# A change to a kernel

A Trainium2 kernel in raw Bass. Each change is traced through the code before it is run; then its result is given, and at the end why.

## The inputs

From the reference program:

~~~python
kernel_name = 'mk_gnn_ffn_d2_gnn_r16_ad7b88'
~~~

The reference program's inputs, by name, type and shape:

~~~text
x: float32 [6250, 256]
src: int32 [100000]
dst: int32 [100000]
edge_weight: float32 [100000]
L0_gnn_W: float32 [256, 256]
L0_gnn_bias: float32 [256]
L0_gnn_gamma: float32 [256]
L0_gnn_beta: float32 [256]
L0_ffn_attention_mask: float32 [8, 1, 1, 256]
L0_ffn_wr: float32 [256, 1]
L0_ffn_br: float32 [1]
L0_ffn_w1: float32 [256, 1024]
L0_ffn_b1: float32 [1024]
L0_ffn_w2: float32 [1024, 256]
L0_ffn_b2: float32 [256]
L1_gnn_W1: float32 [256, 256]
L1_gnn_b1: float32 [256]
L1_gnn_W2: float32 [256, 256]
L1_gnn_b2: float32 [256]
L1_gnn_eps: float32 [1]
L1_gnn_offset: float32 [256]
L1_gnn_scale: float32 [256]
L1_ffn_Wr: float32 [256, 8]
L1_ffn_br: float32 [8]
L1_ffn_ln_g: float32 [8, 256]
L1_ffn_ln_b: float32 [8, 256]
L1_ffn_W1: float32 [8, 256, 1024]
L1_ffn_b1: float32 [8, 1024]
L1_ffn_W2: float32 [8, 1024, 256]
L1_ffn_b2: float32 [8, 256]
~~~

## The kernel

This version passes the check below. Parts that the changes do not touch are left out, as marked.

~~~python
from contextlib import ExitStack, contextmanager
import concourse.bass as bass
from concourse import mybir
ALU = mybir.AluOpType
ACT = mybir.ActivationFunctionType
AX = mybir.AxisListType
F32 = mybir.dt.float32
I32 = mybir.dt.int32
U32 = mybir.dt.uint32
F32R = mybir.dt.float32r
BF16 = mybir.dt.bfloat16
P = 128
D = 256
KD = D // P
N = 6250
NT = -(-N // P)
NLAST = N - (NT - 1) * P
E = 100000
EP = 125
EJ = E // EP
GC = 20
NG = EJ // GC
EG = 5
BLK = 6 * GC
NBLK = -(-EJ // BLK)
RUN = 8
TP, TB = 50, 25
RUNS_D = -(-(GC * EP + NT * (RUN - 1)) // (RUN * P))
SLOT_C = RUNS_D * RUN
BIG = 8192
CHUNKS = -(-(E + NT * (RUN - 1)) // P)
SLOTS = CHUNKS + NT - 1
TRASH = P * CHUNKS
RECORDS = TRASH + RUNS_D * P * RUN
GB = 16
# ... lines 36 to 41 stand in the diff
GROUPS = NT // GROUP
TOPK = max(1, int(0.5 * N)) - 1
NE = 8
HM = 1024
MT = 2 * P
UNITS = -(-NT // 2)
MTILES = (2 * NT * P + NE * (MT - 1)) // MT
SC = MTILES * MT // P
# ... lines 50 to 56 stand in the diff
assert RUN == 8 and P == 128 and RUNS_D <= 4 and NG <= P and NG % EG == 0 and NT <= TP == 2 * TB and NBLK <= 7 and BLK <= P
class Steps:
    def __init__(self, engine, sem):
        self.engine, self.sem, self.base, self.n = engine, sem, 0, 0
    def __call__(self, instruction):
        self.n += 1
        instruction.then_inc(self.sem, 1)
        self.engine.wait_ge(self.sem, self.base + self.n)
    @contextmanager
    def loop(self, first, last, per):
        start = self.base + self.n
        with self.engine.Fori(first, last) as i:
            self.base, self.n = (i - first) * per + start, 0
# ... lines 70 to 75 stand in the diff
def build(nc, x, src, dst, edge_weight, g0_w, g0_bias, g0_gamma, g0_beta, f0_wr_in, f0_br, f0_w1, f0_b1_in, f0_w2, f0_b2_in,
          g1_w1, g1_b1, g1_w2, g1_b2, g1_eps, g1_offset, g1_scale, m_wr, m_br, m_g, m_b, m_w1, m_b1, m_w2, m_b2, out):
    dram = lambda name, shape, dt=F32: nc.dram_tensor(name, shape, dt, kind="Internal").ap()
    table = [dram("table0", (NT * P, D)), dram("table1", (NT * P, D))]
    records = dram("records", (2 * RECORDS,))
    kept_fields = [dram("edge_source", (P, CHUNKS), I32), dram("edge_local", (P, SLOTS)), dram("edge_weights", (P, SLOTS))]
    slot_map = dram("slot_map", (6 * SLOT_COLUMNS, P), I32)
    slot_rank_row, slot_tile_row, slot_ring_row, slot_lo_row, slot_hi_row, slot_row_row = (
        slot_map[f * SLOT_COLUMNS:(f + 1) * SLOT_COLUMNS, :].rearrange("k p -> (k p)")[0:SLOTS] for f in range(6))
# ... lines 85 to 89 left out
    with ctx:
        def sem(name):
            return ctx.enter_context(nc.semaphore(name))
        def sb(name, shape, dt=F32, at=None):
            return (at or ctx).enter_context(nc.sbuf_tensor(name, shape, dt))
# ... lines 95 to 97 left out
        X = sb("X", [P, NT + 1, D])
        ident = sb("ident", [P, P])
        columns = sb("columns", [P, P])
        before = sb("before", [P, P])
# ... lines 102 to 104 left out
        slot_tile, slot_ring = sb("slot_tile", [1, SLOTS], I32), sb("slot_ring", [1, SLOTS], I32)
# ... lines 106 to 112 left out
        expert = sb("expert", [1, P], I32)
# ... lines 114 to 117 left out
        def split_product(pe, to, a_hi, a_lo, b_hi, b_lo, first, last):
            pe.matmul(to, a_hi, b_hi, start=first, stop=False)
            pe.matmul(to, a_hi, b_lo, start=False, stop=False)
# ... lines 121 to 164 left out
        with ExitStack() as scope, nc.Block() as block:
# ... lines 166 to 171 left out
            rows = at_early("rows", [P, 7, 2 * P], F32, 6 * SLOTS)
# ... lines 173 to 182 left out
            earlier = here("earlier", [P, BLK])
# ... lines 184 to 198 left out
            slot_values = here("slot_values", [P, 3, SLOT_COLUMNS])
            slot_columns = here("slot_columns", [P, 6, SLOT_COLUMNS])
            slot_rank, slot_tile_f, ring_no, slot_lo, slot_hi, slot_row = (slot_columns[:, f, :] for f in range(6))
            chunk_of_slot = here("chunk_of_slot", [P, SLOT_COLUMNS])
# ... lines 203 to 210 left out
            passed_of = over[:, SLOT_COLUMNS * NT:2 * SLOT_COLUMNS * NT].rearrange("p (k t) -> p k t", t=NT)
            ring_start = here("ring_start", [P, CHUNKS // RING])
# ... lines 213 to 239 left out
            map_ready, map_turned, map_kept = sem("map_ready"), sem("map_turned"), sem("map_kept")
# ... lines 241 to 263 left out
            def _(sp):
                sp.dma_start(src_i[0:EP, :], src.rearrange("(p j) -> p j", j=EJ)).then_inc(src_in, 16)
                sp.dma_start(dst_i[0:EP, :], dst.rearrange("(p j) -> p j", j=EJ)).then_inc(rest_in, 16)
                sp.dma_start(w_e[0:EP], edge_weight.rearrange("(p j) -> p j", j=EJ)).then_inc(rest_in, 16)
                sp.wait_ge(pads_set, 1)
                sp.dma_start(X[:, 0:NT - 1, :], by_node(x)).then_inc(x_loaded, 16)
                sp.dma_start(X[0:NLAST, NT - 1, :], x[(NT - 1) * P:N, :]).then_inc(x_loaded, 16)
# ... lines 271 to 273 left out
                sp.dma_start(hot[EP:EP + 1, :, :], base_hi[0:TP, :]).then_inc(bases_moved, 16)
                sp.wait_ge(lo_kept, 2)
                sp.dma_start(hot[EP + 1:EP + 2, :, :], base_lo[0:TP, :]).then_inc(bases_moved, 16)
# ... lines 277 to 286 left out
                sp.dma_start(step_rank[:], of_step, allow_slow_non_contiguous=True).then_inc(map_in, 16)
                for to, of in ((slot_tile, slot_tile_row), (slot_ring, slot_ring_row), (tile_of_rank, tile_of_rank_row)):
                    sp.dma_start(to[:], of.rearrange("(a k) -> a k", a=1)).then_inc(map_in, 16)
                for u in range(2):
                    sp.wait_ge(scattered[u], 16 * RUNS_D * (NG // 2))
# ... lines 292 to 295 left out
            def _(pool):
# ... lines 297 to 299 left out
                pool.iota(small_i[:, P + 8:P + 8 + SLOT_COLUMNS], [[P, SLOT_COLUMNS]], base=0, channel_multiplier=1).then_inc(iota_done, 1)
                pool.iota(small_i[:, P + 16:P + 16 + RUNS_D], [[P, RUNS_D]], base=0, channel_multiplier=1).then_inc(iota_done, 1)
                pool.iota(small_i[:, 2 * P:2 * P + NBLK * NG], [[-BLK, NBLK], [GC, NG]], base=0, channel_multiplier=-1).then_inc(iota_done, 1)
                pool.iota(tile_i, [[-1, EJ]], base=0, channel_multiplier=GC).then_inc(iota_done, 1)
                pool.wait_ge(records_clear, 16)
                def scatter(g):
# ... lines 306 to 308 left out
                    if g >= 1:
                        pool.wait_ge(scattered[(g - 1) % 2], 16 * RUNS_D * ((g - 1) // 2 + 1))
# ... lines 311 to 318 left out
            def _(dve):
                dve.memset(X[:, NT - 1:NT + 1, :], 0.0).then_inc(pads_set, 1)
# ... lines 321 to 353 left out
                for t in range(NT):
                    dve.tensor_scalar(hot[0:EP, t, :], tile_b[0:EP, :], float(t), None, ALU.is_equal).then_inc(hot_done, 1)
# ... lines 356 to 378 left out
                dve.tensor_scalar(run_slot[0:NG, 0:NT], first_run[0:NG, :], float(RUN), None, ALU.mult).then_inc(counts_kept, 1)
# ... lines 380 to 386 left out
                dve.tensor_scalar(rank_hot[0:NT, :], columns[0:NT, 0:NT], rank[0:NT, 0:1], None, ALU.is_equal).then_inc(tiles_ordered, 1)
# ... lines 388 to 398 left out
                for bank, n in ((4, 4 * BLK), (5, EJ - 4 * BLK)):
                    at = slice((bank - 4) * 4 * BLK, (bank - 4) * 4 * BLK + n)
                    dve.tensor_tensor(base_lo[0:TP, at], psum[0:TP, bank, 0:n], base_hi[0:TP, at], ALU.subtract).then_inc(lo_kept, 1)
# ... lines 402 to 405 left out
                def spread_edges(k):
                    n = chunk_groups(k)
                    dve.tensor_tensor(spread[0:NG, 0:n, :], edges[0:NG, :].unsqueeze(1).to_broadcast([NG, n, 2 * (NT + 1)]),
                                      ident[0:NG, EG * k:EG * k + n].unsqueeze(2).to_broadcast([NG, n, 2 * (NT + 1)]),
                                      ALU.mult).then_inc(spread_ready, 1)
                def place_runs(k):
# ... lines 412 to 414 left out
                    four = [P, n, RUNS_D, NT + 1]
                    reached = over[:, 0:n * RUNS_D * (NT + 1)].rearrange("p (g d t) -> p g d t", g=n, d=RUNS_D)
                    s(dve.tensor_tensor(reached, of[:, :, 0:NT + 1].unsqueeze(2).to_broadcast(four),
                                        run_no[:].unsqueeze(1).unsqueeze(3).to_broadcast(four), ALU.is_le))
                    s(dve.tensor_tensor(reached, reached, of[:, :, NT + 1:2 * (NT + 1)].unsqueeze(2).to_broadcast(four), ALU.mult))
                    s(dve.tensor_reduce(moved[:, 0:n, :], reached, AX.X, ALU.add))
                    dve.scalar_tensor_tensor(place[:, EG * k:EG * k + n, :], run_no[:].unsqueeze(1).to_broadcast([P, n, RUNS_D]), float(RUN),
# ... lines 422 to 425 left out
                def order_slots():
                    s(dve.tensor_copy(end_i[:], end_of_rank[:, 0:NT]))
                    s(dve.tensor_scalar(end_i[:], end_i[:], 7, None, ALU.logical_shift_right))
                    s(dve.tensor_tensor(last_slot[:], end_i[:], columns[:, 0:NT], ALU.add))
# ... lines 430 to 434 left out
                    wide = [P, SLOT_COLUMNS, NT]
                    s(dve.tensor_tensor(passed, slot_no[:].unsqueeze(2).to_broadcast(wide), last_slot[:].unsqueeze(1).to_broadcast(wide), ALU.is_gt))
                    s(dve.tensor_reduce(slot_rank, passed, AX.X, ALU.add))
                    for f in range(3):
                        s(dve.tensor_tensor(passed_of, passed, rise[:, f, :].unsqueeze(1).to_broadcast(wide), ALU.mult))
                        s(dve.tensor_reduce(slot_values[:, f, :], passed_of, AX.X, ALU.add))
                    s(dve.tensor_tensor(chunk_of_slot[:], slot_no[:], slot_rank, ALU.subtract))
                    s(dve.tensor_scalar(chunk_of_slot[:], chunk_of_slot[:], float(CHUNKS - 1), None, ALU.min))
                    s(dve.tensor_scalar(slot_row, slot_rank, -1.0, part[:, 0:1], ALU.mult, ALU.add))
# ... lines 444 to 457 stand in the diff
                    s(dve.tensor_scalar(chunk_hot[:, 0, :], slot_bounds[:, 2, :], part[:, 0:1], None, ALU.is_equal))
                    s(dve.tensor_scalar(chunk_hot[:, 1, :], slot_bounds[:, 2, :], float(P), part[:, 0:1], ALU.add, ALU.is_equal))
                def read_slots(g):
                    u = g % 2
                    dve.wait_ge(ranked, g + 1)
                    dve.tensor_reduce(slot_i[0:EP, u, :], psum[0:EP, 2 * u:2 * u + 2, 0:GC * TB].rearrange("p b (j t) -> p j b t", t=TB),
                                      AX.XY, ALU.max).then_inc(slots_read, 1)
                for g in range(NG):
                    u = g % 2
                    if u == 0:
# ... lines 468 to 470 left out
                        dve.tensor_scalar(row_i[0:EP], slot_i[0:EP], 3, P - 1, ALU.logical_shift_right, ALU.bitwise_and)
                        s(dve.tensor_scalar(high_i[0:EP], slot_i[0:EP], 7, 3 * RUN, ALU.logical_shift_right, ALU.bitwise_and))
                        s(dve.scalar_tensor_tensor(column_i[0:EP], slot_i[0:EP], RUN - 1, high_i[0:EP], ALU.bitwise_and, ALU.bitwise_or))
                        s(dve.tensor_tensor(to_column[0:EP].rearrange("p u j c -> p (u j) c"),
                                            column_i[0:EP].rearrange("p u j -> p (u j)").unsqueeze(2).to_broadcast([EP, 2 * GC, SLOT_C]),
                                            columns[0:EP, 0:SLOT_C].unsqueeze(1).to_broadcast([EP, 2 * GC, SLOT_C]), ALU.is_equal))
                    if g >= 2:
                        dve.wait_ge(permuted, g - 1)
                    dve.tensor_tensor(value[0:EP, u, :, :, :].rearrange("p j f c -> p f j c"),
                                      to_column[0:EP, u, :, :].unsqueeze(1).to_broadcast([EP, 2, GC, SLOT_C]),
                                      fields[0:EP, :, g * GC:(g + 1) * GC].unsqueeze(3).to_broadcast([EP, 2, GC, SLOT_C]), ALU.mult)
                    for q in range(ROW_PIECES):
                        of = slice(q * GC // ROW_PIECES, (q + 1) * GC // ROW_PIECES)
                        shape = [EP, GC // ROW_PIECES, P]
                        dve.tensor_tensor(to_row[0:EP, u, of, :], row_i[0:EP, u, of].unsqueeze(2).to_broadcast(shape),
                                          columns[0:EP, :].unsqueeze(1).to_broadcast(shape), ALU.is_equal).then_inc(to_row_ready, 1)
# ... lines 487 to 499 left out
            def _(act):
                act.wait_ge(counts_made, BASES)
                act.copy(base_hi[0:TP, 0:4 * BLK], psum[0:TP, 4, 0:4 * BLK]).then_inc(hi_kept, 1)
                act.copy(base_hi[0:TP, 4 * BLK:EJ], psum[0:TP, 5, 0:EJ - 4 * BLK]).then_inc(hi_kept, 1)
                for g in range(NG):
# ... lines 505 to 507 left out
                    if g >= 2:
                        act.wait_ge(scattered[g % 2], 16 * RUNS_D * (g // 2))
# ... lines 510 to 521 left out
                act.copy(slot_rows[:], psum[0:6 * SLOT_COLUMNS, 7, 0:P]).then_inc(map_kept, 1)
            @block.tensor
            def _(pe):
# ... lines 525 to 575 left out
                for g in range(NG):
# ... lines 577 to 582 left out
                    for j in range(GC):
                        if j % (GC // ROW_PIECES) == 0:
                            pe.wait_ge(to_row_ready, ROW_PIECES * g + j * ROW_PIECES // GC + 1)
# ... lines 586 to 593 left out
                pe.wait_ge(map_ready, 1)
                pe.transpose(psum[0:6 * SLOT_COLUMNS, 7, 0:P], slot_columns[:].rearrange("p f k -> p (f k)"), ident[:]).then_inc(map_turned, 1)
        A = sb("A", [P, 2 * UNITS, D], at=graph)
        complete = sb("complete", [1, STEPS], at=graph)
        finished = sb("finished", [1, STEPS + 1], at=graph)
        finish_tile = sb("finish_tile", [1, STEPS], I32, at=graph)
        def edge_fields(scope, name):
            return (sb(name + "source", [P, CHUNKS], I32, at=scope), sb(name + "local", [P, SLOTS], at=scope), sb(name + "weight", [P, SLOTS], at=scope))
# ... lines 602 to 616 left out
        source, local, weight = edge_fields(field_scope, "e0_")
        class EdgeFields:
            def __init__(self, here):
                self.code_i, self.local_i = field_ints[:, 0, :], field_ints[:, 1, :]
                self.rows_in = [sem("rows_in0"), sem("rows_in1")]
                self.turned, self.slots_turned = sem("fields_turned"), sem("slots_turned")
                self.sources_made, self.locals_made, self.weights_made = (sem(w) for w in ("sources_made", "locals_made", "weights_made"))
                self.fields_out = sem("fields_out")
# ... lines 625 to 628 left out
            def load(self, sp):
                by_chunk = records[0:2 * TRASH].rearrange("(c w) -> c w", w=2 * P)
                for b in range(7):
                    n = self.rows_of(b, CHUNKS)
                    sp.dma_start(rows[0:n, b, :], by_chunk[b * P:b * P + n, :]).then_inc(self.rows_in[b // 4], 16)
            def keep(self, sp):
                sp.wait_ge(self.weights_made, 2)
                for of, to in zip((source, local, weight), kept_fields):
                    sp.dma_start(to, of[:]).then_inc(self.fields_out, 16)
                sp.wait_ge(self.fields_out, 48)
            def turn(self, pe):
# ... lines 640 to 646 left out
                for b in range(7):
                    n, own = self.rows_of(b, SLOTS), self.rows_of(b, CHUNKS)
                    for f in range(2):
                        to = psum[:, 2 + 2 * f + b // 4, b % 4 * P:b % 4 * P + n]
# ... lines 651 to 655 left out
            def make(self, dve):
                code_i, local_i = self.code_i, self.local_i
                for h, (start, end) in enumerate(self.halves(CHUNKS)):
# ... lines 659 to 663 left out
                    dve.tensor_scalar(source[:, start:end], code_i[:, 0:n], 7, None, ALU.logical_shift_right).then_inc(self.sources_made, 1)
                dve.wait_ge(self.sources_made, 2)
                for h, (start, end) in enumerate(self.halves(SLOTS)):
# ... lines 667 to 672 left out
                    dve.tensor_copy(local[:, start:end], local_i[:, 0:n]).then_inc(self.locals_made, 1)
                    dve.tensor_tensor(weight[:, start:end], psum[:, 4 + h, 0:n], in_slot[:, start:end], ALU.mult).then_inc(self.weights_made, 1)
                dve.wait_ge(self.locals_made, 2)
                dve.wait_ge(self.weights_made, 2)
        class FinishedTile:
            def __init__(self, here, name):
                self.rows = here("rows", [P, D])
                self.staged, self.turned = sem(name + "staged"), sem(name + "tile_turned")
            def stage(self, act, k, t):
                wait(act, self.turned, k)
                act.copy(self.rows[:], row(A, t)).then_inc(self.staged, 1)
# ... lines 684 to 689 left out
        class NodeRows:
            def __init__(self, here):
                self.tile = FinishedTile(here, "g0_")
                self.w = here("w", [P, KD, D])
                self.xt = here("xt", [P, KD, P])
                self.loaded = sem("g0_w_in")
                self.xt_out, self.across, self.across_out = (sem("g0_" + w) for w in ("xt_out", "across", "across_out"))
                self.counted = sem("g0_counted")
# ... lines 698 to 726 left out
        class GraphTiles:
# ... lines 728 to 731 left out
            def __init__(self, here):
                self.tile = FinishedTile(here, "g1_")
                self.wr = here("wr", [P, KD, NE])
                self.normal, self.normal_t = here("normal", [P, D]), here("normal_t", [P, D])
                self.ln_stat, self.ln_moments = here("ln_stat", [P, 6]), here("ln_moments", [P, 2])
                self.ln_root, self.ln_inverse, self.ln_scale = here("ln_root", [P, 2]), here("ln_inverse", [P, 2]), here("ln_scale", [P, 1])
                self.ln_var, self.ln_root_ready = sem("g1_ln_var"), sem("g1_ln_root")
                self.ln_step = sem("g1_ln_step")
                self.normal_ready, self.landed, self.stored = sem("g1_normal"), sem("g1_normal_landed"), sem("g1_normal_stored")
                self.normal_turned, self.normal_out = sem("g1_normal_turned"), sem("g1_normal_out")
                self.scored, self.scores_kept = sem("g1_scored"), sem("g1_scores_kept")
                self.w1, self.w2 = here("w1", [P, KD, D]), here("w2", [P, KD, D])
                self.b1, self.b2 = here("b1", [P, KD]), here("b2", [1, D])
                self.scale = here("scale", [P, D])
                self.xt, self.hidden = here("xt", [P, KD, P]), here("hidden", [P, KD, P])
                self.result, self.centred = here("result", [P, D]), here("centred", [P, D])
                self.stat, self.mean_var, self.root = here("stat", [P, 6]), here("mean_var", [P, 2]), here("root", [P, 1])
                self.loaded = sem("g1_params")
                self.xt_out = sem("g1_xt_out")
                self.hid, self.hid_out, self.made, self.made_out = (sem("g1_" + w) for w in ("hid", "hid_out", "made", "made_out"))
                self.var_ready, self.root_ready = sem("g1_var"), sem("g1_root")
                self.step, self.stat_open = sem("g1_tile_step"), sem("g1_stat_open")
# ... lines 754 to 806 left out
            def add(self, dve, k, t):
# ... lines 808 to 810 left out
                done(dve.scalar_tensor_tensor(row(X, t), self.centred[:], self.root[:, 0:1], row(X, t), ALU.mult, ALU.add))
            def take_stats(self, dve, k, t):
                done = self.ln_steps_of(dve, k, 0)
                dve.sem_inc(self.stat_open, 1)
                done(dve.bn_stats(self.ln_stat[:], row(X, t)))
# ... lines 816 to 823 left out
            def normalise(self, dve, k, t):
# ... lines 825 to 827 left out
                wait(dve, self.scores_kept, k)
                dve.tensor_tensor(self.ln_scale[:], self.ln_root[:, 0:1], self.ln_inverse[:, 1:2], ALU.mult)
                wait(dve, self.stored, k)
                wait(dve, self.normal_turned, k)
                dve.tensor_scalar(self.normal[:], row(X, t), self.ln_moments[:, 0:1], self.ln_inverse[:, 0:1],
                                  ALU.subtract, ALU.mult).then_inc(self.normal_ready, 1)
            def store_normal(self, sp, k, t):
# ... lines 835 to 840 stand in the diff
                pe.wait_ge(self.normal_ready, k + 1)
                wait(pe, self.normal_out, k)
                for i in range(KD):
                    ins = pe.transpose(psum[:, self.BANK_OF, i * P:(i + 1) * P], self.normal[:, i * P:(i + 1) * P], ident[:])
                ins.then_inc(self.normal_turned, 1)
            def keep_normal_turned(self, act, k):
                act.wait_ge(self.normal_turned, k + 1)
# ... lines 848 to 860 left out
                               scale=self.ln_scale[:, 0:1]).then_inc(self.scores_kept, 1)
        def order_finishes(dve):
            s(dve.tensor_copy(complete[:], step_rank[:]))
            s(dve.memset(complete[:, 0:1], 0.0))
            s(dve.memset(finished[:, 0:1], 0.0))
            s(dve.tensor_tensor_scan(finished[:, 1:], ones[0:1, 0:STEPS], complete[:], 0.0, ALU.add, ALU.min))
            s(dve.tensor_tensor(complete[:], finished[:, 1:], finished[:, 0:STEPS], ALU.subtract))
# ... lines 868 to 880 stand in the diff
                tiles_of = GraphTiles(here) if through_mlp else NodeRows(here)
                edges = None if through_mlp else EdgeFields(here)
                def landed_by(first):
                    return (GB * (first + GSEM - 1) + GB - 1) // (GB + 1) // GSEM
# ... lines 885 to 892 stand in the diff
                    of_tiles = "the order is clamped to the tiles"
                    rank = nc.values_load(finish_tile[0:1, n:n + 1], engines=(engine,), min_val=0, max_val=NT,
                                          skip_runtime_bounds_check_because=of_tiles)
                    return nc.values_load(tile_of_rank[0:1, bass.ds(rank, 1)], engines=(engine,), min_val=0, max_val=NT,
                                          skip_runtime_bounds_check_because=of_tiles)
                def last_tile(engine):
                    return engine.value_load(tile_of_rank[0:1, NT - 1:NT], min_val=0, max_val=NT - 1)
                @block.sync
                def _(sp):
                    if not through_mlp:
                        edges.load(sp)
# ... lines 904 to 920 stand in the diff
                        if not through_mlp and q * GSEM in (0, 4 * P):
                            pool.wait_ge(edges.sources_made, 1 + (q > 0))
                        for half in range(2):
                            first = q * GSEM + half * (GSEM // 2)
                            last_user = first + GSEM // 2 - 1 - RING + (NT - 1)
                            done = last_user // 2 + 1 if first >= RING else 0
                            if q >= 8:
                                done = max(done, first_slot_after(q - 8) // 2 + 1)
# ... lines 929 to 936 stand in the diff
                def _(dve):
                    def make_routes(n, g):
                        for j in range(g * GSEM, (g + 1) * GSEM):
                            ins = dve.tensor_scalar(route[:, (n * GB + j) % (GB + GSEM), :], columns[:], local[:, n * GB + j:n * GB + j + 1],
                                                    weight[:, n * GB + j:n * GB + j + 1], ALU.is_equal, ALU.mult)
                        ins.then_inc(routed, 1)
                    def add_sums(n, g):
                        first = n * GB + g * GSEM
                        _, tiles = nc.values_load_multi_w_load_instructions(
                            slot_tile[0:1, first:first + GSEM], engines=(mybir.EngineType.DVE,), min_val=0, max_val=NT - 1,
                            skip_runtime_bounds_check_because="the map is clamped to the tiles")
                        if n + 1 < STEPS:
                            make_routes(n + 1, g)
                        for j in range(GSEM):
                            c = first + j
                            to = row(A, tiles[j])
                            if j % 2 == 0:
                                dve.wait_ge(pairs_summed, c // 2 + 1)
                            dve.wait_ge(added, c + 1)
                            dve.tensor_tensor(to, to, sums_of(c), ALU.add).then_inc(added, 1)
                    if not through_mlp:
# ... lines 958 to 960 left out
                    if not through_mlp:
# ... lines 962 to 964 left out
                    for n in range(STEPS):
                        for g in range(GROUPS_OF):
                            add_sums(n, g)
                            if not through_mlp and n >= 1 and g == 3:
                                tiles_of.count(dve, n - 1, tile_to_finish(n, mybir.EngineType.DVE))
                            if through_mlp and n >= 2 and g == 1:
                                tiles_of.centre(dve, n - 2)
                            if through_mlp and n >= 3 and g == 0:
                                t = tile_to_finish(n - 2, mybir.EngineType.DVE)
                                tiles_of.add(dve, n - 3, t)
                                tiles_of.take_stats(dve, n - 3, t)
                            if through_mlp and n >= 3 and g == 1:
                                tiles_of.normalise(dve, n - 3, t)
                    if through_mlp:
                        t = tile_to_finish(STEPS - 2, mybir.EngineType.DVE)
# ... lines 980 to 983 left out
                        t = tile_to_finish(STEPS - 1, mybir.EngineType.DVE)
# ... lines 985 to 997 left out
                def _(pe):
                    if through_mlp:
                        pe.wait_ge(tiles_of.loaded, tiles_of.LOADS * 16)
                    asked = [0]
                    if not through_mlp:
                        edges.turn(pe)
                    for n in range(STEPS):
                        u = n % 2
                        for g in range(GROUPS_OF):
                            pe.wait_ge(routed, n * GROUPS_OF + g + 1)
# ... lines 1008 to 1016 stand in the diff
                                if c % 2 == 0 and c >= 2 * BANKS:
                                    pe.wait_ge(added, c - 2 * BANKS + 3)
                                ins = pe.matmul(sums_of(c), route[:, c % (GB + GSEM), :], row(got, at[j % GSEM]), start=True, stop=True)
                                if c % 2 == 1:
                                    ins.then_inc(pairs_summed, 1)
                            if through_mlp and n >= 2 and g == 0:
                                tiles_of.second_product(pe, n - 2)
                            if through_mlp and n >= 4 and g == 0:
# ... lines 1025 to 1027 left out
                            if n >= 1 and g == (3 if through_mlp else 2):
                                tiles_of.first_product(pe, n - 1)
                            if through_mlp and n >= 3 and g == 3:
                                tiles_of.turn_normal(pe, n - 3)
                    if through_mlp:
# ... lines 1033 to 1047 left out
                def _(act):
                    if through_mlp:
                        act.wait_ge(tiles_of.loaded, tiles_of.LOADS * 16)
                    for n in range(1, STEPS):
                        act.wait_ge(added, n * GB + 1)
                        t = tile_to_finish(n, mybir.EngineType.Activation)
                        tiles_of.tile.stage(act, n - 1, t)
                        if through_mlp:
                            if n >= 2:
                                tiles_of.keep_result(act, n - 2)
                            if n >= 4:
                                tiles_of.keep_scores(act, n - 4, tile_to_finish(n - 3, mybir.EngineType.Activation))
# ... lines 1060 to 1070 left out
                    if through_mlp:
# ... lines 1072 to 1074 left out
                        act.wait_ge(added, SLOTS + 1)
# ... lines 1076 to 1090 left out
                    else:
                        act.wait_ge(added, SLOTS + 1)
# ... lines 1093 to 1101 left out
        with nc.Block() as block:
# ... lines 1103 to 1136 left out
            row_ready, landed, stored = sem("t1_row_ready"), sem("t1_landed"), sem("t1_stored")
# ... lines 1138 to 1147 left out
            class TopK:
                PRODUCTS = 12
                def __init__(self):
                    of = lambda what, shape, dt=F32: here("topk_" + what, shape, dt)
                    self.valid, self.sign, self.key = of("valid", [P, NT]), of("sign", [P, NT], I32), of("key", [P, NT], I32)
                    self.half_i, self.hi, self.lo = of("half_i", [P, NT], I32), of("hi", [P, NT]), of("lo", [P, NT])
                    self.junk, self.reached = of("junk", [P, NT]), of("reached", [P, DIGITS, NT], BF16)
                    self.T_hi, self.T_lo = of("T_hi", [P, 1]), of("T_lo", [P, 1])
                    self.cand, self.hits, self.enough = (of(w, [P, DIGITS]) for w in ("cand", "hits", "enough"))
                    self.digit, self.want = of("digit", [P, 1]), of("want", [P, 1])
                    self.above, self.equal = of("above", [P, NT]), of("equal", [P, NT])
                    self.rank, self.colsum = of("rank", [P, NT]), self.junk
# ... lines 1160 to 1167 left out
                def search(self, dve, s):
# ... lines 1169 to 1180 left out
                    def find(keys, T, at):
                        wide = [P, DIGITS, NT]
                        for d in range(4):
# ... lines 1184 to 1187 left out
                            dve.tensor_reduce(hits[:], self.reached[:], AX.X, ALU.add).then_inc(counted, 1)
                            dve.wait_ge(counted_all, at + d + 1)
# ... lines 1190 to 1217 left out
            def _(sp):
# ... lines 1219 to 1222 left out
                for m in range(UNITS):
                    if m == UNITS - 3:
                        sp.wait_ge(hid, HB * UNITS)
                        for to, of in zip(later, kept_fields):
                            sp.dma_start(to[:], of).then_inc(loaded, 16)
                    sp.wait_ge(row_ready, tiles_in(m).stop)
                    sp.dma_start(pair_of(table_rows, m), normal_of(m)).then_inc(landed, 16)
                    sp.wait_ge(landed, 16 * (m + 1))
# ... lines 1231 to 1233 left out
            def _(pe):
# ... lines 1235 to 1304 left out
            def _(act):
                def activate(first, end):
                    for k in range(KD):
                        own = A[:, 2 * first:min(2 * end, NT), k * P:(k + 1) * P]
                        act.activation(own, own, ACT.Relu, bias=shift[:, k:k + 1], scale=gain[:, k:k + 1]).then_inc(active, 1)
# ... lines 1310 to 1366 left out
            def _(pool):
# ... lines 1368 to 1382 left out
            def _(dve):
# ... lines 1384 to 1425 left out
                def normalise(p):
                    wait(dve, turned, p - 1)
                    for j, t in enumerate(tiles_in(p)):
                        normalise_tile(dve, normal_of(p)[:, j, :], X, t).then_inc(normal, 1)
# ... lines 1430 to 1473 left out
                def normalise_made(m):
                    tiles = tiles_in(m)
                    wait(dve, stored, m - 1)
                    for j, t in enumerate(tiles):
                        normalise_tile(dve, normal_of(m)[:, j, :], X, t).then_inc(row_ready, 1)
# ... lines 1479 to 1493 left out
        source, local, weight = later
# ... lines 1495 to 1500 left out
        with ExitStack() as scope, nc.Block() as block:
# ... lines 1502 to 1511 left out
            nodes, homes = here("nodes", [P, 2, 2], I32), here("homes", [P, 2, 2], I32)
            rows = here("rows", [P, 2, 2, D + NE])
# ... lines 1514 to 1521 left out
            def early(what, shape, dt=F32):
                size = 2 if dt is BF16 else 4
                for n in shape[1:]:
                    size *= n
                at, routing_at[0] = routing_at[0], routing_at[0] + (size + 31) // 32 * 32
                assert routing_at[0] <= inner_end
                return nc.alloc_sbuf_tensor_at("r_" + what, shape, dt, offset=at)
            C = 2 * NT
# ... lines 1530 to 1537 left out
            past, exp_f = early("past", [P, NE]), early("exp_f", [P, 1])
            at = early("at", [P, C, NE])
            slot_f, slot, slot_part = early("slot_f", [P, C]), early("slot", [P, C], I32), early("slot_part", [P, C], I32)
            slot_lo, slot_hi = early("slot_lo", [P, C]), early("slot_hi", [P, C])
            is_lo = early("is_lo", [P, 2, 2 * GROUP, P], BF16)
            is_hi = early("is_hi", [P, 2, 2 * GROUP, SC], BF16)
            fields = here("fields", [P, 2, 2, 2 * GROUP, SC], BF16)
# ... lines 1545 to 1553 left out
            rows_in = [sem("e_rows0"), sem("e_rows1")]
            params = sem("e_params")
            w1_in, w2_in = [sem("e_w1_in0"), sem("e_w1_in1")], [sem("e_w2_in0"), sem("e_w2_in1")]
            w1_hi_ready, w1_ready = sem("e_w1_hi"), sem("e_w1_ready")
            w2_hi_ready, w2_ready = sem("e_w2_hi"), sem("e_w2_ready")
            turned, x_ready = sem("e_turned"), sem("e_x_ready")
            hid, hid_out, h_hi, h_split = sem("e_hid"), sem("e_hid_out"), sem("e_h_hi"), sem("e_h_split")
# ... lines 1561 to 1567 stand in the diff
                    def part(d):
                        if isinstance(n, int) and n + d < 0 or d >= left:
                            return None
                        return n + d, (u + d) % 2
                    return part
                pairs = engine.value_load(tile_pairs[0:1, 0:1], min_val=MIN_PAIRS - PEELED, max_val=MTILES // 2 - PEELED)
                for n in range(start, 2):
                    work(at(n, n % 2, 4))
                with (loop or engine.Fori)(1, pairs + (PEELED - 2)) as i:
                    for u in range(2):
                        work(at(2 * i + u, u, 4))
                for r in range(4):
                    work(at(2 * pairs + (2 * PEELED - 4 + r), r % 2, 4 - r))
                return pairs
            def expert_of(engine, m):
                return bass.ds(engine.value_load(expert[0:1, bass.ds(m, 1)], min_val=0, max_val=NE - 1), 1)
# ... lines 1584 to 1586 left out
            def _(sp):
# ... lines 1588 to 1598 left out
                sp.dma_start(by_node(out), X[:, 0:NT - 1, :]).then_inc(kept, 16)
                sp.dma_start(out[(NT - 1) * P:N, :], X[0:N - (NT - 1) * P, NT - 1, :]).then_inc(kept, 16)
# ... lines 1601 to 1605 left out
                sp.dma_start(expert_table[0:NT * P, D:D + NE].rearrange("(t p) e -> p t e", p=P), dense[:],
                             allow_slow_non_contiguous=True).then_inc(kept, 16)
                sp.dma_start(expert_table[NT * P:(NT + 1) * P, D:D + NE], dense[:, 0, :],
                             allow_slow_non_contiguous=True).then_inc(kept, 16)
# ... lines 1610 to 1615 left out
            def _(pool):
                def add_rows(m, u):
                    pool.wait_ge(scaled, 2 * m + 2)
                    wait(pool, added[1 - u], uses(m - 1, 1 - u, 32) + 32 if not (isinstance(m, int) and m == 0) else 0)
                    pool.tensor_copy(homes[:, u, :], home_of[:, bass.ds(2 * m, 2)]).then_inc(homes_ready, 1)
# ... lines 1621 to 1625 left out
                def work(part):
                    if part(3):
# ... lines 1628 to 1630 left out
                        pool.tensor_copy(nodes[:, u, :], node_of[:, bass.ds(2 * m, 2)]).then_inc(nodes_ready, 1)
                        pool.wait_ge(nodes_ready, m + 1)
                        pool.sem_inc(dma_open, 1)
                        for j in range(2):
                            pool.indirect_dma_start(
                                rows[:, u, j, :], None, expert_table,
                                bass.IndirectOffsetOnAxis(ap=nodes[:, u, j:j + 1].bitcast(U32), axis=0)).then_inc(rows_in[u], 16)
                    if part(-1):
                        add_rows(*part(-1))
                pool.tensor_copy(before_b[:], before[:]).then_inc(prepared, 1)
                pool.tensor_copy(ones_b[:], ones[:]).then_inc(prepared, 1)
                pool.tensor_copy(columns_b[:], columns[:]).then_inc(prepared, 1)
# ... lines 1643 to 1646 left out
                for j in range(2):
                    pool.tensor_scalar(past_end[:, j:j + 1], part[:], float((NT + j) * P + 1), None, ALU.add).then_inc(prepared, 1)
# ... lines 1649 to 1661 left out
            def _(pe):
# ... lines 1663 to 1724 left out
            def _(dve):
# ... lines 1726 to 1772 left out
                numbers = columns[:, 0:NE].unsqueeze(1).to_broadcast([P, NT, NE])
# ... lines 1774 to 1787 left out
                dve.tensor_reduce(count[:], hot[:].rearrange("p t k e -> p e (t k)"), AX.X, ALU.add).then_inc(chosen, 1)
# ... lines 1789 to 1804 left out
                dve.tensor_scalar(exp_f[:], exp_f[:], float(NE - 1), None, ALU.min).then_inc(chosen, 1)
# ... lines 1806 to 1827 left out
                def map_and_shares():
# ... lines 1829 to 1833 left out
                    dve.tensor_scalar(tile_pairs[:], tile_pairs[:], float(-PEELED), None, ALU.add).then_inc(chosen, 1)
                    dve.wait_ge(ranked, PAST_TURNED)
                    dve.tensor_copy(expert[:], psum[0:1, 7, 0:P]).then_inc(chosen, 1)
# ... lines 1837 to 1841 left out
                dve.wait_ge(placed, GROUPS)
# ... lines 1843 to 1851 left out
            def _(act):
                def scale_rows(m, u):
                    for j in range(2):
                        act.wait_ge(made_out, 2 * m + (j + 1))
                        act.activation(y[:, u, j, :], y[:, u, j, :], ACT.Copy, scale=share_of[:, bass.ds(2 * m + j, 1)]).then_inc(scaled, 1)
# ... lines 1857 to 1886 left out
                for g in range(GROUPS):
# ... lines 1888 to 1892 left out
                    for i in range(GROUP):
                        act.activation(fields[:, u, 1, 2 * i:2 * i + 2, :].rearrange("p c h -> p (c h)"),
                                       is_hi[:, u, 2 * i:2 * i + 2, :].rearrange("p c h -> p (c h)"),
                                       ACT.Copy, scale=float(P * (g * GROUP + i))).then_inc(fields_ready, 1)
# ... lines 1897 to 1930 left out
~~~

## The check

Each version is built for the chip and then run in the instruction-level simulator with its race detector on. The run must end, and the outputs must be finite and agree with the reference within bounds. A version can fail by a data race, a semaphore race, a deadlock, NaN or inf, wrong values, a read of memory that it has not written, or a refusal by the build. The simulator fills memory that was never written with NaN and refuses most reads of bytes that still belong to an earlier tile.

## Change 1, to the kernel above

~~~diff
--- before.py
+++ after.py
@@ -36,6 +36,10 @@
 GSEM = 4
 STEPS = SLOTS // GB
 RING = 56
+HAND = RING - 1
+HAND_PLACES = 3
+PLACES = HAND + HAND_PLACES
+ROUND = HAND_PLACES * RING
 SLOT_COLUMNS = -(-SLOTS // P)
 BANK = 512
 GROUP = 7
@@ -50,7 +54,7 @@
 MIN_PAIRS = 2 * NT * P // (2 * MT)
 PEELED = 4
 assert MIN_PAIRS > PEELED and (MTILES - 2 * MIN_PAIRS) * MT % (2 * P) == 0
-assert EP * EJ == E and NG * GC == EJ and RUNS_D * RUN * P < BIG and CHUNKS % GSEM == 0 and SLOTS % GB == 0 and RING % GSEM == 0 and NT % GROUP == 0 and GROUPS % 2 == 1
+assert EP * EJ == E and NG * GC == EJ and RUNS_D * RUN * P < BIG and CHUNKS % GSEM == 0 and CHUNKS % RING == 0 and SLOTS % GB == 0 and RING % GSEM == 0 and NT % GROUP == 0 and GROUPS % 2 == 1
 LN_EPS = 1e-5
 assert E + NT * (RUN - 1) <= NT * GB * P and CHUNKS <= NT * GB and NT - 1 < RING
 assert STEPS - 1 >= NT and GB * (STEPS - 1) >= (GB + 1) * (NT - 1)
@@ -70,6 +74,8 @@
             yield i
             assert self.n == per, self.n
         self.base, self.n = start + (last - first) * per, 0
+def place_of(c):
+    return HAND + c // RING % HAND_PLACES if c % RING == HAND else c % RING
 def wait(engine, sem, value):
     if not (isinstance(value, int) and value <= 0):
         engine.wait_ge(sem, value)
@@ -444,14 +450,21 @@
                     s(dve.scalar_tensor_tensor(slot_lo, chunk_of_slot[:], -float(P), slot_values[:, 0, :], ALU.mult, ALU.add))
                     s(dve.tensor_scalar(slot_hi, slot_values[:, 2, :], size_of_rank[:, 0:1], None, ALU.add))
                     s(dve.tensor_tensor(slot_hi, slot_hi, slot_lo, ALU.add))
-                    rings = CHUNKS // RING
-                    past_ring = passed_of[:, :, 0:rings]
-                    s(dve.tensor_scalar(ring_start[:], columns[:, 1:1 + rings], float(RING), None, ALU.mult))
-                    s(dve.tensor_tensor(past_ring, chunk_of_slot[:].unsqueeze(2).to_broadcast([P, SLOT_COLUMNS, rings]),
-                                        ring_start[:].unsqueeze(1).to_broadcast([P, SLOT_COLUMNS, rings]), ALU.is_ge))
-                    s(dve.tensor_reduce(ring_no, past_ring, AX.X, ALU.add))
+                    def count_started(to, every):
+                        n = (CHUNKS - 1) // every
+                        past, start = passed_of[:, :, 0:n], ring_start[:, 0:n]
+                        s(dve.tensor_scalar(start, columns[:, 1:1 + n], float(every), None, ALU.mult))
+                        s(dve.tensor_tensor(past, chunk_of_slot[:].unsqueeze(2).to_broadcast([P, SLOT_COLUMNS, n]),
+                                            start.unsqueeze(1).to_broadcast([P, SLOT_COLUMNS, n]), ALU.is_ge))
+                        s(dve.tensor_reduce(to, past, AX.X, ALU.add))
+                    turn_no, hand_no = slot_values[:, 0, :], slot_values[:, 2, :]
+                    count_started(turn_no, RING)
+                    count_started(hand_no, ROUND)
                     s(dve.tensor_scalar(slot_tile_f, slot_values[:, 1, :], rank_tile_f[:, 0:1], None, ALU.add))
-                    dve.scalar_tensor_tensor(ring_no, ring_no, -float(RING), chunk_of_slot[:], ALU.mult, ALU.add).then_inc(map_ready, 1)
+                    s(dve.scalar_tensor_tensor(hand_no, hand_no, -float(HAND_PLACES), turn_no, ALU.mult, ALU.add))
+                    s(dve.scalar_tensor_tensor(ring_no, turn_no, -float(RING), chunk_of_slot[:], ALU.mult, ALU.add))
+                    s(dve.scalar_tensor_tensor(hand_no, ring_no, float(HAND), hand_no, ALU.is_equal, ALU.mult))
+                    dve.tensor_tensor(ring_no, ring_no, hand_no, ALU.add).then_inc(map_ready, 1)
                     dve.wait_ge(bounds_in, 48)
                     s(dve.tensor_scalar(in_slot[:], slot_bounds[:, 0, :], part[:, 0:1], None, ALU.is_le))
                     s(dve.scalar_tensor_tensor(in_slot[:], slot_bounds[:, 1, :], part[:, 0:1], in_slot[:], ALU.is_gt, ALU.mult))
@@ -835,6 +848,7 @@
                 sp.wait_ge(self.normal_ready, k + 1)
                 sp.dma_start(expert_table[:, 0:D].rearrange("(t p) d -> p t d", p=P)[:, bass.ds(t, 1), :],
                              self.normal[:].rearrange("p (a d) -> p a d", a=1)).then_inc(self.landed, 16)
+            def let_normal(self, sp, k):
                 sp.wait_ge(self.landed, 16 * k + 16)
                 sp.sem_inc(self.stored, 1)
             def turn_normal(self, pe, k):
@@ -868,13 +882,56 @@
             s(dve.scalar_tensor_tensor(complete[:], finished[:, 0:STEPS], -float(NT), complete[:], ALU.add, ALU.mult))
             s(dve.tensor_scalar(finish_tile[:, 0:STEPS], complete[:], float(NT), None, ALU.add))
         gathered = [sem(f"gathered{u}") for u in range(8)]
+        class HandRows:
+            LOAD = 8
+            HALF = P // 2
+            def __init__(self, turns, before):
+                self.chunks = [RING * k + HAND for k in turns]
+                self.before = before
+                self.numbers = expert[:].rearrange("a (h p) -> a h p", h=2)
+            def numbers_known(self, i):
+                return 16 * (self.before + i + 1)
+            def rows_landed(self, i):
+                earlier = -(-(self.before - i % 2) // 2) if self.before else 0
+                return 16 * P * (earlier + i // 2 + 1)
+            def ask(self, sp, i, h):
+                c = self.chunks[i]
+                sp.dma_start(self.numbers[:, h, :], kept_fields[0][h * self.HALF:(h + 1) * self.HALF, c:c + 1].rearrange("p a -> a p"),
+                             allow_slow_non_contiguous=True).then_inc(hand_numbers_in[h], 16)
+            def fetch(self, sp, got, rows, pairs_summed, start, end):
+                for r in range(start, min(end, P * len(self.chunks)), self.LOAD):
+                    i, p = divmod(r, P)
+                    h, c = p // self.HALF, self.chunks[i]
+                    if r == 0:
+                        self.ask(sp, 0, 0)
+                        self.ask(sp, 0, 1)
+                    if p == 0 and c >= ROUND:
+                        sp.wait_ge(pairs_summed, (c - ROUND + NT - 1) // 2 + 1)
+                    if p % self.HALF == 0:
+                        sp.wait_ge(hand_numbers_in[h], self.numbers_known(i))
+                    _, nodes = nc.values_load_multi_w_load_instructions(
+                        self.numbers[0:1, h, p % self.HALF:p % self.HALF + self.LOAD], engines=(mybir.EngineType.SP,), min_val=0, max_val=NT * P - 1,
+                        skip_runtime_bounds_check_because="a source is a node")
+                    for j in range(self.LOAD):
+                        sp.dma_start(got[p + j:p + j + 1, place_of(c), :], rows[bass.ds(nodes[j], 1), :]).then_inc(hand_landed[i % 2], 16)
+                    if p % self.HALF == self.HALF - self.LOAD and i + 1 < len(self.chunks):
+                        self.ask(sp, i + 1, h)
+            def wait_landed(self, pe, q):
+                for i, c in enumerate(self.chunks):
+                    if c // GSEM == q:
+                        pe.wait_ge(hand_landed[i % 2], self.rows_landed(i))
+        hand_numbers_in, hand_landed = ([sem(f"hand_{w}{u}") for u in range(2)] for w in ("numbers", "landed"))
+        hands = (HandRows(range(CHUNKS // RING), 0), HandRows(range(CHUNKS // RING), CHUNKS // RING))
+        def gathers_of(q, hand):
+            return [c for c in range(q * GSEM, (q + 1) * GSEM) if c not in hand.chunks]
         def aggregate(rows, name, through_mlp, source, local, weight):
             BANKS = 6 if through_mlp else 7
             GROUPS_OF = GB // GSEM
             FINISHES = STEPS - 1
+            hand = hands[through_mlp]
             with ExitStack() as scope, nc.Block() as block:
                 here = lambda what, shape, dt=F32: sb(name + what, shape, dt, scope)
-                got = here("got", [P, RING, D])
+                got = here("got", [P, PLACES, D])
                 route = here("route", [P, GB + GSEM, P])
                 added = sem(name + "added")
                 routed, pairs_summed = sem(name + "routed"), sem(name + "pairs_summed")
@@ -885,8 +942,9 @@
                 def first_slot_after(q):
                     return next(first for first in range(0, SLOTS, GSEM) if landed_by(first) >= q)
                 def gathered_after(q):
-                    earlier = -(-(CHUNKS // GSEM - q % 8) // 8) if through_mlp else 0
-                    return (earlier + q // 8 + 1) * (16 * GSEM)
+                    own = sum(len(gathers_of(at, hand)) for at in range(q % 8, q + 1, 8))
+                    before = sum(len(gathers_of(at, hands[0])) for at in range(q % 8, CHUNKS // GSEM, 8)) if through_mlp else 0
+                    return 16 * (before + own)
                 def sums_of(c):
                     return psum[:, c // 2 % BANKS, c % 2 * D:(c % 2 + 1) * D]
                 def tile_to_finish(n, engine):
@@ -904,17 +962,25 @@
                     tiles_of.load(sp)
                     if not through_mlp:
                         edges.keep(sp)
+                        hand.fetch(sp, got, rows, pairs_summed, 0, P)
                         for to, of in ((f0_gamma, g0_gamma), (f0_beta, g0_beta), (f0_bias, g0_bias), (f0_b1, f0_b1_in)):
                             sp.dma_start(to[:], of).then_inc(params, 16)
                         for to, of in ((f0_wr, f0_wr_in), (f0_br_row, f0_br), (f0_eps, g1_eps)):
                             sp.dma_start(to[:], of.partition_broadcast(P)).then_inc(params, 16)
                         sp.dma_start(f0_b2[:], f0_b2_in.rearrange("(a n) -> a n", a=1)).then_inc(params, 16)
                         sp.dma_start(f0_first[:].rearrange("p (k n) -> p k n", k=KD), f0_w1.rearrange("(k p) n -> p k n", p=P)).then_inc(params, 16)
+                        hand.fetch(sp, got, rows, pairs_summed, P, P * CHUNKS)
                         sp.wait_ge(params, 144)
                     if through_mlp:
+                        handed = lambda k: (P * (GB * k + RING + GB)) // RING // hand.LOAD * hand.LOAD
+                        hand.fetch(sp, got, rows, pairs_summed, 0, handed(0))
                         for k in range(FINISHES):
                             tiles_of.store_normal(sp, k, tile_to_finish(k + 1, mybir.EngineType.SP))
+                            hand.fetch(sp, got, rows, pairs_summed, handed(k), handed(k) + hand.LOAD)
+                            tiles_of.let_normal(sp, k)
+                            hand.fetch(sp, got, rows, pairs_summed, handed(k) + hand.LOAD, handed(k + 1))
                         tiles_of.store_normal(sp, FINISHES, last_tile(sp))
+                        tiles_of.let_normal(sp, FINISHES)
                 @block.gpsimd
                 def _(pool):
                     for q in range(CHUNKS // GSEM):
@@ -929,8 +995,10 @@
                             wait(pool, pairs_summed, done)
                             pool.sem_inc(dma_open, 1)
                             for c in range(first, first + GSEM // 2):
+                                if c in hand.chunks:
+                                    continue
                                 pool.indirect_dma_start(
-                                    got[:, c % RING, :], None, rows,
+                                    got[:, place_of(c), :], None, rows,
                                     bass.IndirectOffsetOnAxis(ap=source[:, c:c + 1].bitcast(U32), axis=0)
                                 ).then_inc(gathered[q % 8], 16)
                 @block.vector
@@ -1008,9 +1076,10 @@
                             first = n * GB + g * GSEM
                             for q in range(asked[0], landed_by(first) + 1):
                                 pe.wait_ge(gathered[q % 8], gathered_after(q))
+                                hand.wait_landed(pe, q)
                             asked[0] = landed_by(first) + 1
                             _, at = nc.values_load_multi_w_load_instructions(
-                                slot_ring[0:1, first:first + GSEM], engines=(mybir.EngineType.PE,), min_val=0, max_val=RING - 1,
+                                slot_ring[0:1, first:first + GSEM], engines=(mybir.EngineType.PE,), min_val=0, max_val=PLACES - 1,
                                 skip_runtime_bounds_check_because="the ring's places are below its size")
                             for j in range(g * GSEM, (g + 1) * GSEM):
                                 c = n * GB + j
@@ -1561,7 +1630,6 @@
             made, made_out = sem("e_made"), sem("e_made_out")
             scaled, homes_ready = sem("e_scaled"), sem("e_homes_ready")
             added = [sem("e_added0"), sem("e_added1")]
-            finished = sem("e_finished")
             QUARTER = HB * MT // 4
             def rounds(engine, start, work, loop=None):
                 def at(n, u, left):
~~~

### Trace

**Step 1. The diff, hunk by hunk.**
- Constants: HAND=55, HAND_PLACES=3, PLACES=58, ROUND=168, and an assert CHUNKS % RING == 0.
- `place_of(c)`: every 56th chunk rotates over places 55, 56, 57.
- `order_slots`: new place arithmetic in `slot_values` planes 0 and 2, `passed_of` and `ring_start`; `map_ready` moves to a new last instruction.
- `store_normal` is split, and the wait on `landed` moves into `let_normal`.
- `HandRows`: SP fetches the hand chunks row by row, with source numbers in `expert` and semaphores `hand_numbers_in[2]` and `hand_landed[2]`.
- `got` grows from 56 to 58 places; `gathered_after` is recounted; Pool skips hand chunks; PE gains `wait_landed` and bound PLACES-1.
- The semaphore `e_finished` is removed.

**Step 2. Numbers.** NT=49. CHUNKS = ceil(100343/128) = 784 = 14*56, so the new assert holds. SLOTS=832, STEPS=52, SLOT_COLUMNS=7. Hand chunks are 55, 111, 167, 223, ..., 783, that is 56i+55 for i=0..13. Each sits in q=14i+13.

**Step 3. Does the device map agree with `place_of`?** `count_started(turn_no, 56)` uses n=783//56=13 starts, 56..728, giving chunk//56. `ring_start` holds 14 columns. With 168, n=4 and starts run 168..672, giving chunk//168. Then hand_no = turn - 3*(turn//3) = turn%3, ring_no = chunk - 56*turn, and hand_no is kept only where ring_no is 55. Chunk 783: turn 13, hand count 4, hand_no 1, place 56; `place_of(783)` = 55+13%3 = 56. Chunk 55 gives 55 and chunk 167 gives 57. Planes 0 and 2 were last read, among the printed lines, by `slot_lo` and `slot_hi`, each waited through `s`. Plane 1 is intact when `slot_tile_f` reads it. The last `tensor_tensor` carries `map_ready`, and everything before it has been waited for. The map is right.

**Step 4. Gather counts.** q=13 has three gathers, and its wait on `gathered[5]` is 16*(4+3)=112. Pool issues the same ones, since `if c in hand.chunks: continue` skips only chunk 55. The second pass adds the first pass's totals through `before`. Counts agree.

**Step 5. Source numbers.** `edges.keep(sp)` waits for `fields_out` 48 before `ask` reads `kept_fields[0]`. `ask(sp, i + 1, h)` comes only after SP has waited `numbers_known(i)` for that half and loaded all 64 values, so at most one DMA per half semaphore is in flight. For i=0 the wait is 16, for i=13 it is 224, and the second pass begins at 240. `expert` is written by DVE only in the later expert block. Operands are [1,64] to [1,64] and [1,256] to [1,256], which are legal for a DMA.

**Step 6. Can a row overwrite a place still in use?** i=3, c=223 reuses chunk 55's place 55. SP waits `pairs_summed` >= (223-168+48)//2+1 = 52, so slots 0..103 are summed. Chunk 55's last slot is at most 55+48=103. This closes for i>=3. i=0, 1, 2 have separate fresh places, and the second pass starts after the first block.

**Step 7. Can the second pass deadlock?** handed(k)=128*(16k+72)//56 rounded down to 8: handed(0)=160, handed(6)=384. PE needs chunk 56i+55 near slot 59.5i+51. For i=1 that is step 6, needing 256 rows, issued after store 2, which DVE supplies in step 5. For i=3, row 384 follows store 6 (step 9), while its wait needs only slot 103 (step 6). For i=13, PE asks near step 51; 1792 rows are issued after store 44, normalised at step 47. No cycle shows. `let_normal` still waits for `landed` before signalling `stored`.

**Step 8. Final values of `hand_landed`.** i=0 waits for 2048 on semaphore 0, i=1 for 2048 on semaphore 1, i=2 for 4096 on semaphore 0. The second pass has earlier=7 for both parities and starts at 16384. The last group asks (16*831+15)//17//4=195, so i=13 is waited too. Totals are consistent.

**Step 9. Can a wait on `hand_landed` be met by other increments?** Semaphores alternate with `i % 2`, while places are reused with distance 3. i=2 has c=167, and `if p == 0 and c >= ROUND` is false. In the first pass SP issues 128 rows of i=0, then i=1, then i=2, and waits only for numbers. No line waits for the rows of i=0, nor for PE to pass its wait of 2048. Thus 127 landed rows of i=0 (2032) plus one row of i=2 (16) can meet `pe.wait_ge(hand_landed[0], 2048)`.

**Step 10. Does issue order on SP close it?** The Trainium skill's page on DMA says completion is not FIFO per issuing engine, and that two DMAs in flight sharing one semaphore let the later one fill the earlier's count. The waits on numbers are on `hand_numbers_in`, and none is on `hand_landed`.

**Step 11. Does the later pacing close it?** Take i=5, c=335. Its wait reaches slot 335-120=215. PE's wait for i=3 (chunk 223, q=55) is made at the first group with (16*(s+3)+15)//17//4 >= 55, so 16s+63 >= 3740, s >= 229.8, hence s=232. Slot 215 is before that. The increments of i=5 may therefore start before PE passes the wait for i=3. The pacing guarantees only that the wait for i-3 has passed, while the semaphore is shared with i-2. By contrast, Pool's gathers carry `if q >= 8: done = max(done, first_slot_after(q - 8) // 2 + 1)`, exactly the passage of the wait eight groups back on the same semaphore. The hand path has no counterpart.

**Step 12. Remaining places.** `got` grows by 2048 bytes per partition; the total cannot be formed because declarations are left out. Semaphores grow by net three, and their total is also not visible.

**Step 13. Weighing.** The map, counts, place reuse and progress hold. The unclosed point is `hand_landed`: two semaphores for fetches paced three apart, with the first three not paced at all. It is present in the first pass at i=0 against i=2, on every schedule, since no wait exists there. A resulting early read of `got` would be a consequence, with the ambiguous wait met first. The forecast is a semaphore race.

Verdict before the run: it fails with a semaphore race (chance of passing: 27 in 100).

### Result

The version failed with a semaphore race.

~~~text
SemaphoreRace: SP (I-5439) increments semaphore 154:hand_landed0 from 2048 to 2064 and is not ordered after PE (I-31214)'s wait for it >= 2048, which can be met by SP (I-3598) (incremented it to 16), SP (I-3603) (incremented it to 32), SP (I-3608) (incremented it to 48), SP (I-3613) (incremented it to 64), SP (I-3618) (incremented it to 80), SP (I-3623) (incremented it to 96), SP (I-3628) (incremented it to 112), SP (I-3633) (incremented it to 128), SP (I-3655) (incremented it to 144), SP (I-3660) (incremented it to 160), SP (I-3665) (incremented it to 176), SP (I-3670) (incremented it to 192), SP (I-3675) (incremented it to 208), SP (I-3680) (incremented it to 224), SP (I-3685) (incremented it to 240), SP (I-3690) (incremented it to 256), SP (I-3712) (incremented it to 272), SP (I-3717) (incremented it to 288), SP (I-3722) (incremented it to 304), SP (I-3727) (incremented it to 320), SP
~~~

## Trying a fix

Step 9 found this: PE (I-31214) waits for `hand_landed0` >= 2048, the 128 rows of chunk 55, and SP (I-5439), taking it to 2064, is the first row of chunk 167. The repair must order fetch i after PE's wait for fetch i-2, as Pool does with `first_slot_after`, needing no further semaphore.

~~~diff
--- before.py
+++ after.py
@@ -906,6 +906,7 @@
                         self.ask(sp, 0, 0)
                         self.ask(sp, 0, 1)
-                    if p == 0 and c >= ROUND:
-                        sp.wait_ge(pairs_summed, (c - ROUND + NT - 1) // 2 + 1)
+                    if p == 0 and i >= 2:
+                        passed = self.first_slot_after(self.chunks[i - 2] // GSEM)
+                        sp.wait_ge(pairs_summed, max(c - ROUND + NT - 1, passed) // 2 + 1)
                     if p % self.HALF == 0:
                         sp.wait_ge(hand_numbers_in[h], self.numbers_known(i))
@@ -942,4 +943,5 @@
                 def first_slot_after(q):
                     return next(first for first in range(0, SLOTS, GSEM) if landed_by(first) >= q)
+                hand.first_slot_after = first_slot_after
                 def gathered_after(q):
                     own = sum(len(gathers_of(at, hand)) for at in range(q % 8, q + 1, 8))
~~~

Chunk 167 now waits for 27 pairs, past slot 52 where PE waits for chunk 55; chunk 335 waits for 117 pairs, past slot 232. Chunk 783 waits for 355, which `normalise` of 41 already implies, so the second pass shows no cycle. Counts, semaphores and space stay as they were. The remaining risk is a second fault among left-out lines, or in the row loads, that the race hid. Chance of passing: 77 in 100.

The patched version passed the check.

The run confirms that the waits order the shared counts and that both passes end; it was not run on a chip. The patch cures the fault. It gives up some run-ahead: chunk 167 is no longer free, and chunk 783 waits for 355 pairs where 332 guard its place. "The repair must order fetch i after PE's wait for fetch i-2" is stricter than the rule. With two semaphores SP could instead wait until the rows of fetch i-2 have landed, which orders fetch i after the increments that PE's wait counted. A third semaphore in `hand_landed` would match the existing distance of three.

## Why change 1 failed

An increment that a wait for at least a count did not count is safe when it is ordered after that wait, or after the increments that the wait counted. The first row of i=2 was ordered after neither.

Before the change Pool gathered these rows as well, on `gathered[q % 8]`, and its `if q >= 8` line kept each reuse of a semaphore behind PE's earlier wait.

The Trainium skill's DMA page says completion is not FIFO per issuing engine, and that a later DMA on a shared semaphore can fill an earlier one's count.

The trace in hindsight. The forecast was right. Steps 9 and 10 decided it. Step 11's later pair also recounts: i=5 is released after slot 215, while PE's wait for i=3 comes at slot 232. The message does not show that pair; the patched version holds i=5 for 117 pairs, which covers slot 232.

Step 7 has one false number: "For i=1 that is step 6". Chunk 111 has q=27, so 16s+63 >= 1836 gives s >= 110.8, the group at slot 112, which is step 7. The conclusion on progress is unharmed, since store 2 is supplied in step 5.

Step 5's claim that `expert` is written "only in the later expert block" rests partly on left-out lines. The space and semaphore totals in step 12 stayed open there; this build reached the simulator.

To carry over. When DMAs into rotating buffers count on rotating semaphores, compare the semaphore's reuse distance with the distance that the issuer's wait paces, unless the issuer has itself waited for the earlier increments on that semaphore. Check the first trips too, where that wait is skipped, because issue order on SP does not order completions.
